# Attention step order reworked across pipeline trips, with value outputs moved to the matmul PSUM pool and a second buffer for the shared product tile

A Trainium2 kernel in Tile, reviewed for correctness before it was run.

## The reference

~~~python
import numpy as np
import jax
import jax.numpy as jnp
def _softmax(x, axis=-1):
    return jax.nn.softmax(x, axis=axis)
def _gelu(x):
    return jax.nn.gelu(x, approximate=True)
def _silu(x):
    return jax.nn.silu(x)
def _sigmoid(x):
    return jax.nn.sigmoid(x)
def _layernorm(x, axis=-1, eps=1e-5):
    m = jnp.mean(x, axis=axis, keepdims=True)
    v = jnp.var(x, axis=axis, keepdims=True)
    return (x - m) / jnp.sqrt(v + eps)
def _scatter_add(tgt, idx, src, axis=0):
    return tgt.at[idx].add(src)
def _segment_sum(src, seg, n):
    return jax.ops.segment_sum(src, seg, n)
kernel_name = 'mk_adj_preln_d2_adj_512_15693a'
def setup_inputs(seed: int = 0):
    np.random.seed(seed)
    _w = jnp.asarray
    def _rec_inputs():
        import jax
        import jax.numpy as jnp
        _gk = jax.random.key(seed)
        x = 7.22e-05 + 1 * jax.random.normal(jax.random.fold_in(_gk, 1), (128, 128, 512), jnp.float32)
        _w = (1.0 + jnp.arange(128, dtype=jnp.float32)) ** -0.5
        _w = _w / _w.mean()
        _pij = jnp.clip(0.125 * _w[:, None] * _w[None, :], 0.0, 1.0)
        _a = jax.random.uniform(jax.random.fold_in(_gk, 2), (128, 128)) < _pij
        _af = _a.astype(jnp.float32)
        adj = _af
        return x, adj
    x, adj = _rec_inputs()
    def _L0_gnn_setup():
        import jax, jax.numpy as jnp
        import numpy as np
        B, N, D = (8, 2048, 512)
        key = jax.random.key(seed)
        k1, k2, k3, k4, k5 = jax.random.split(key, 5)
        neuron_states = jax.random.normal(k1, (B, N, D), dtype=jnp.float32)
        adjacency = jax.random.randint(k2, (N, N), 0, 2).astype(jnp.float32)
        scale = 1.0 / np.sqrt(D)
        Wq = jax.random.normal(k3, (D, D), dtype=jnp.float32) * scale
        Wk = jax.random.normal(k4, (D, D), dtype=jnp.float32) * scale
        Wv = jax.random.normal(k5, (D, D), dtype=jnp.float32) * scale
        return {'neuron_states': neuron_states, 'adjacency': adjacency, 'Wq': Wq, 'Wk': Wk, 'Wv': Wv}
    _L0_gnn_all = _L0_gnn_setup()
    _L0_gnn_in = {k: v for k, v in _L0_gnn_all.items() if k in ('Wq', 'Wk', 'Wv', )}
    del _L0_gnn_all
    def _L1_gnn_setup():
        import jax, jax.numpy as jnp
        import numpy as np
        B, N, D = (4, 2048, 512)
        H, HD = (8, 64)
        key = jax.random.key(seed)
        ks = jax.random.split(key, 6)
        x = jax.random.normal(ks[0], (B, N, D), dtype=jnp.float32)
        adj = (jax.random.uniform(ks[1], (N, N)) < 0.1).astype(jnp.float32)
        adj = jnp.maximum(adj, jnp.eye(N, dtype=jnp.float32))
        s = 0.02
        Wq = jax.random.normal(ks[2], (D, H * HD), dtype=jnp.float32) * s
        Wk = jax.random.normal(ks[3], (D, H * HD), dtype=jnp.float32) * s
        Wv = jax.random.normal(ks[4], (D, H * HD), dtype=jnp.float32) * s
        bq = jnp.zeros((H * HD,), dtype=jnp.float32)
        bk = jnp.zeros((H * HD,), dtype=jnp.float32)
        bv = jnp.zeros((H * HD,), dtype=jnp.float32)
        return {'x': x, 'adj': adj, 'Wq': Wq, 'bq': bq, 'Wk': Wk, 'bk': bk, 'Wv': Wv, 'bv': bv}
    _L1_gnn_all = _L1_gnn_setup()
    _L1_gnn_in = {k: v for k, v in _L1_gnn_all.items() if k in ('Wq', 'bq', 'Wk', 'bk', 'Wv', 'bv', )}
    del _L1_gnn_all
    return {
        "x": x,
        "adj": adj,
        "L0_gnn_Wq": _L0_gnn_in["Wq"],
        "L0_gnn_Wk": _L0_gnn_in["Wk"],
        "L0_gnn_Wv": _L0_gnn_in["Wv"],
        "L1_gnn_Wq": _L1_gnn_in["Wq"],
        "L1_gnn_bq": _L1_gnn_in["bq"],
        "L1_gnn_Wk": _L1_gnn_in["Wk"],
        "L1_gnn_bk": _L1_gnn_in["bk"],
        "L1_gnn_Wv": _L1_gnn_in["Wv"],
        "L1_gnn_bv": _L1_gnn_in["bv"],
    }
def reference(x, adj, L0_gnn_Wq, L0_gnn_Wk, L0_gnn_Wv, L1_gnn_Wq, L1_gnn_bq, L1_gnn_Wk, L1_gnn_bk, L1_gnn_Wv, L1_gnn_bv):
    import jax
    import jax.numpy as jnp
    def _L0_gnn_ref(neuron_states, adjacency, Wq, Wk, Wv):
        import jax, jax.numpy as jnp
        import numpy as np
        B, N, D = (8, 2048, 512)
        q = jnp.einsum('bnd,ed->bne', neuron_states, Wq)
        k = jnp.einsum('bnd,ed->bne', neuron_states, Wk)
        v = jnp.einsum('bnd,ed->bne', neuron_states, Wv)
        rel = jnp.einsum('bnd,bmd->bnm', q, k)
        rel = adjacency.T[None, :, :] * rel
        rel = rel / jnp.linalg.norm(rel, axis=2, keepdims=True)
        return jnp.einsum('bnm,bmd->bnd', rel, v)
    def _L1_gnn_ref(x, adj, Wq, bq, Wk, bk, Wv, bv):
        import jax, jax.numpy as jnp
        import numpy as np
        B, N, D = (4, 2048, 512)
        H, HD = (8, 64)
        b, n, _ = x.shape
        q = (x @ Wq + bq).reshape(b, n, H, HD)
        k = (x @ Wk + bk).reshape(b, n, H, HD)
        v = (x @ Wv + bv).reshape(b, n, H, HD)
        scores = jnp.einsum('bihd,bjhd->bhij', q, k) / jnp.sqrt(jnp.float32(HD))
        mask = jnp.where(adj == 0, jnp.float32(-1000000000.0), jnp.float32(0.0))
        scores = scores + mask[None, None, :, :]
        weights = jax.nn.softmax(scores, axis=-1)
        out = jnp.einsum('bhij,bjhd->bihd', weights, v)
        return out.reshape(b, n, H * HD)
    h = jnp.maximum(_layernorm(x, axis=-1), 0.0)
    x = x + _L0_gnn_ref(h, adj, L0_gnn_Wq, L0_gnn_Wk, L0_gnn_Wv)
    h = jnp.maximum(_layernorm(x, axis=-1), 0.0)
    x = x + _L1_gnn_ref(h, adj, L1_gnn_Wq, L1_gnn_bq, L1_gnn_Wk, L1_gnn_bk, L1_gnn_Wv, L1_gnn_bv)
    return x
_drawn_inputs = setup_inputs
def setup_inputs(seed=0):
    import zlib
    import numpy as np
    out = dict(_drawn_inputs(seed))
    spreads = {'L1_gnn_bq': (0.0, 0.8), 'L1_gnn_bk': (0.0, 0.8), 'L1_gnn_bv': (0.0, 0.1)}
    factors = {'L1_gnn_Wq': 8.0, 'L1_gnn_Wk': 8.0}
    for name, (base, spread) in spreads.items():
        noise = np.random.default_rng([zlib.crc32(name.encode()), seed]).standard_normal(out[name].shape)
        drawn = base * np.exp(spread * noise) if base else spread * noise
        out[name] = jnp.asarray(drawn.astype(out[name].dtype))
    for name, factor in factors.items():
        out[name] = (out[name] * factor).astype(out[name].dtype)
    return out
~~~

## The kernel before

This version passed the check below.

~~~python
from contextlib import ExitStack
import concourse.bass as bass
import concourse.tile as tile
from concourse import mybir
from concourse.bass import ts
from concourse.masks import make_identity
from concourse._compat import with_exitstack
F32 = mybir.dt.float32
AF = mybir.ActivationFunctionType
ALU = mybir.AluOpType
AX = mybir.AxisListType
P = 128
G = 4
EPS = 1e-5
NEG = -1.0e9
@with_exitstack
def kernel_body(
    ctx: ExitStack,
    tc: tile.TileContext,
    x: bass.AP,
    adj: bass.AP,
    wq0: bass.AP,
    wk0: bass.AP,
    wv0: bass.AP,
    wq1: bass.AP,
    bq1: bass.AP,
    wk1: bass.AP,
    bk1: bass.AP,
    wv1: bass.AP,
    bv1: bass.AP,
    out: bass.AP,
):
    nc = tc.nc
    B, N, D = x.shape
    assert N == P and B % G == 0
    KD = D // P
    H, HD = 8, 64
    NH = KD
    NG = B // G
    HF = D // 2
    PSUM = bass.MemoryType.PSUM
    const = ctx.enter_context(tc.tile_pool(name="const", bufs=1))
    xpool = ctx.enter_context(tc.tile_pool(name="xpool", bufs=8))
    hpool = ctx.enter_context(tc.tile_pool(name="hpool", bufs=1))
    ppool = ctx.enter_context(tc.tile_pool(name="ppool", bufs=1))
    rpool = ctx.enter_context(tc.tile_pool(name="rpool", bufs=4))
    npool = ctx.enter_context(tc.tile_pool(name="npool", bufs=3))
    tpool = ctx.enter_context(tc.tile_pool(name="tpool", bufs=2))
    wpool = ctx.enter_context(tc.tile_pool(name="wpool", bufs=3))
    work = ctx.enter_context(tc.tile_pool(name="work", bufs=2))
    small = ctx.enter_context(tc.tile_pool(name="small", bufs=8))
    scratch = ctx.enter_context(
        tc.tile_pool(name="scratch", bufs=4, space=bass.MemoryType.DRAM)
    )
    ps_mm = ctx.enter_context(tc.tile_pool(name="ps_mm", bufs=4, space=PSUM))
    ps_s = ctx.enter_context(tc.tile_pool(name="ps_s", bufs=1, space=PSUM))
    ps_o = ctx.enter_context(tc.tile_pool(name="ps_o", bufs=2, space=PSUM))
    x_tiles = {}
    def load(g: int, b: int, queue):
        xb = xpool.tile([P, D], F32, tag="xb", name=f"xb_{g}_{b}")
        queue.dma_start(xb, x[g * G + b])
        x_tiles[g, b] = xb
    ident = const.tile([P, P], F32, tag="ident", name="ident")
    make_identity(nc, ident)
    ones = const.tile([P, 32], F32, tag="ones", name="ones")
    nc.vector.memset(ones, 1.0)
    mhalf = const.tile([P, G], F32, tag="mhalf", name="mhalf")
    nc.vector.memset(mhalf, -0.5)
    W11, W21, W22, T1, T2, T3, T4N = range(7)
    wc = {
        n: const.tile([P, 7, 2, HF], F32, tag=f"wc_{n}", name=f"wc_{n}") for n in ("a", "v0", "q", "k", "v1")
    }
    def sums(n: str, w12, eng):
        c = wc[n]
        eng.tensor_tensor(c[:, T1], w12, c[:, W11], ALU.subtract)
        eng.tensor_tensor(c[:, T2], c[:, W22], c[:, T1], ALU.subtract)
        eng.tensor_tensor(c[:, T3], c[:, W22], w12, ALU.subtract)
        eng.tensor_tensor(c[:, T4N], c[:, W21], c[:, T2], ALU.subtract)
    raw = {}
    for name, w, tag in (("q", wq0, "pq"), ("k", wk0, "pk"), ("v", wv0, "pv0")):
        raw[name] = ppool.tile([P, KD, D], F32, tag=tag, name=f"raw_{name}")
    for k in range(KD):
        for name, w, queue in (("q", wq0, nc.scalar), ("k", wk0, nc.sync)):
            queue.dma_start(raw[name][:, k, :], w[ts(k, P), :])
    for b in range(G):
        load(0, b, nc.sync)
    adj_sb = const.tile([P, P], F32, tag="adj", name="adj_sb")
    nc.sync.dma_start(adj_sb, adj)
    nc.sync.dma_start(raw["v"], wv0.rearrange("(k p) d -> p k d", p=P))
    mask = const.tile([P, P], F32, tag="mask", name="mask")
    bq_sb = const.tile([P, NH], F32, tag="bq", name="bq_sb")
    bk_sb = const.tile([P, NH], F32, tag="bk", name="bk_sb")
    bv_sb = const.tile([P, H * HD], F32, tag="bv", name="bv_sb")
    w12 = {}
    def place(n: str, m: int, ps, w12, copy):
        copy(wc[n][:, W11 if m < 2 else W21, m % 2, :], ps[:, 0:HF])
        copy(w12[:, m, :] if m < 2 else wc[n][:, W22, m % 2, :], ps[:, HF:D])
    def weights0(between):
        a12 = rpool.tile([P, 2, HF], F32, tag="r", name="a12")
        idle = ps_o.tile([P, P], F32, tag="po", name="idle")
        for _ in range(16):
            nc.tensor.transpose(idle, ident, ident)
        pa = [ps_mm.tile([P, D], F32, tag="mm", name=f"pa_{m}") for m in range(KD)]
        for k in range(KD):
            for m in range(KD):
                nc.tensor.matmul(
                    pa[m], lhsT=raw["q"][:, k, ts(m, P)], rhs=raw["k"][:, k, :],
                    start=(k == 0), stop=(k == KD - 1),
                )
            if k == KD - 2:
                between()
        for m in range(KD):
            place("a", m, pa[m], a12, nc.vector.tensor_copy)
        sums("a", a12, nc.vector)
    def weights_v0():
        v12 = rpool.tile([P, 2, HF], F32, tag="r", name="v12")
        for m in range(KD):
            pt = ps_mm.tile([P, KD, P], F32, tag="mm", name=f"pwv_{m}")
            for k in range(KD):
                nc.tensor.transpose(pt[:, k, :], raw["v"][:, k, ts(m, P)], ident)
            place("v0", m, pt.rearrange("p k e -> p (k e)"), v12, nc.scalar.copy)
        w12["v0"] = v12
        nc.vector.tensor_scalar(mask, adj_sb, 0.0, NEG, ALU.is_equal, ALU.mult)
    def load1():
        for name, w in (("q", wq1), ("k", wk1), ("v1", wv1)):
            wr = w.rearrange("(k p) d -> p k d", p=P)
            nc.gpsimd.dma_start(
                wc[name][:, W11 : W21 + 1].rearrange("p h k d -> p (h k) d"), wr[:, :, 0:HF]
            )
            nc.gpsimd.dma_start(wc[name][:, W22], wr[:, 2:4, HF:D])
            w12[name] = wpool.tile([P, 2, HF], F32, tag="wT", name=f"w12_{name}")
            nc.gpsimd.dma_start(w12[name], wr[:, 0:2, HF:D])
        nc.gpsimd.dma_start(bq_sb, bq1.rearrange("(e p) -> p e", p=P))
        nc.gpsimd.dma_start(bk_sb, bk1.rearrange("(e p) -> p e", p=P))
        nc.gpsimd.dma_start(bv_sb, bv1.partition_broadcast(P))
    class Weights1:
        def scale(self):
            SC = HD**-0.5
            nc.scalar.mul(wc["q"][:, 0:3], wc["q"][:, 0:3], SC)
            nc.scalar.mul(w12["q"], w12["q"], SC)
            nc.scalar.mul(bq_sb, bq_sb, SC)
        def sumw(self):
            sums("v0", w12["v0"], nc.gpsimd)
        def sumq(self):
            sums("q", w12["q"], nc.vector)
        def sumk(self):
            sums("k", w12["k"], nc.vector)
        def sumv(self):
            sums("v1", w12["v1"], nc.gpsimd)
    EN = mybir.EngineType
    TB, BK = 4, 32
    def send_blocks(src, n: int, name: str):
        f = 8 * BK // n
        d = scratch.tile([n, P, TB, f], F32, tag=f"d{n}", name=f"d_{name}")
        nc.scalar.dma_start(d.rearrange("n p j f -> p n (j f)"), src.rearrange("p n j f -> p n (j f)"))
        return d
    def fetch_blocks(d, n: int, name: str):
        u = tpool.tile([P, n * TB, 8 * BK // n], F32, tag="u", name=f"u_{name}")
        dv = d.rearrange("n (i q) j f -> j q (n i) f", q=BK)
        for j in range(TB):
            nc.sync.dma_start(u[j * BK : (j + 1) * BK], dv[j])
        return u
    class Product:
        def __init__(self, layer, n: str, dest, turned: bool, bias=None, name: str = ""):
            self.h, self.c, self.dest, self.turned = layer, wc[n], dest, turned
            self.bias, self.name, self.ps, self.r = bias, name, {}, {}
        def quarter(self, i, j):
            if self.turned:
                return self.dest[:, 2 * j : 2 * j + 2, i * HF : (i + 1) * HF]
            return self.dest[:, 2 * i : 2 * i + 2, j * HF : (j + 1) * HF]
        def mm(self, bank: str, w: int, xs, first: bool):
            if first:
                self.ps[bank] = ps_mm.tile([P, 2, HF], F32, tag="mm", name=f"{self.name}_{bank}")
            ps = self.ps[bank]
            for m in range(2):
                for k in range(2):
                    ws, xk = self.c[:, w, k, :], xs[:, k, :]
                    lhsT, rhs = (ws[:, ts(m, P)], xk) if self.turned else (xk[:, ts(m, P)], ws)
                    nc.tensor.matmul(
                        ps[:, m, :], lhsT=lhsT, rhs=rhs,
                        start=first and m == 0 and k == 0, stop=k == 1, skip_group_check=True,
                    )
            return ps
        def copy(self, to, ps, j):
            if self.bias is None:
                nc.scalar.copy(to, ps)
            elif self.turned:
                for m in range(2):
                    nc.scalar.activation(
                        to[:, m, :], ps[:, m, :], AF.Identity,
                        bias=self.bias[:, 2 * j + m : 2 * j + m + 1],
                    )
            else:
                row = self.bias[:, j * HF : (j + 1) * HF]
                nc.vector.tensor_tensor(to, ps, row[:, None, :].to_broadcast([P, 2, HF]), ALU.add)
        def keep(self, key: str, ps, j):
            self.r[key] = rpool.tile([P, 2, HF], F32, tag="r", name=f"{self.name}_{key}")
            self.copy(self.r[key], ps, j)
        def add(self, i, j, ps, key: str):
            nc.vector.tensor_tensor(self.quarter(i, j), ps, self.r.pop(key), ALU.add)
        def P1(self):
            self.keep("r1", self.mm("x", W11, self.h.x11, True), 0)
        def P2(self):
            self.add(0, 0, self.mm("y", W21, self.h.x12, True), "r1")
        def P5(self):
            self.keep("r5", self.mm("z", T1, self.h.s[0], True), 1)
        def P6(self):
            self.keep("r2", self.mm("x", T2, self.h.s[1], False), 1)
        def P3(self):
            self.add(0, 1, self.mm("z", W22, self.h.s[3], False), "r2")
        def P7(self):
            self.add(1, 1, self.mm("x", T3, self.h.s[2], False), "r5")
        def P4(self):
            self.copy(self.quarter(1, 0), self.mm("x", T4N, self.h.x22, False), 0)
    class Layer:
        n: int
        def __init__(self, g: int):
            n, self.g = self.n, g
            self.mv = small.tile([P, G, 2], F32, tag=f"mv{n}", bufs=2, name=f"mv{n}_{g}")
            self.rstd = small.tile([P, G], F32, tag=f"rstd{n}", bufs=2, name=f"rstd{n}_{g}")
            self.shift = small.tile([P, G], F32, tag=f"shift{n}", bufs=2, name=f"shift{n}_{g}")
            self.half, self.d, self.u = {}, {}, {}
        def load(self, b):
            if (self.g, b) not in x_tiles:
                load(self.g, b, nc.gpsimd)
        def stat(self, b):
            n, g = self.n, self.g
            st = small.tile([P, 6], F32, tag=f"st{n}", name=f"st{n}_{g}_{b}")
            nc.vector.bn_stats(st, x_tiles[g, b])
            nc.vector.bn_aggr(self.mv[:, b, :], st)
        def inv(self, i):
            two = slice(2 * i, 2 * i + 2)
            mean, rstd, shift = self.mv[:, two, 0], self.rstd[:, two], self.shift[:, two]
            nc.gpsimd.tensor_scalar(rstd, self.mv[:, two, 1], EPS, None, ALU.add)
            nc.gpsimd.tensor_tensor(rstd, rstd, mhalf[:, 0:2], ALU.pow)
            nc.gpsimd.tensor_scalar(shift, mean, -1.0, None, ALU.mult)
            nc.gpsimd.tensor_tensor(shift, shift, rstd, ALU.mult)
        def hn(self, i):
            n, g = self.n, self.g
            hn = npool.tile([P, 2, TB, KD, BK], F32, tag="e", name=f"hn{n}_{g}_{i}")
            for r in range(2):
                b = 2 * i + r
                nc.scalar.activation(
                    hn[:, r], x_tiles[g, b].rearrange("p (k j q) -> p j k q", j=TB, q=BK), AF.Relu,
                    bias=self.shift[:, b : b + 1], scale=self.rstd[:, b : b + 1],
                )
            self.d[i] = send_blocks(hn.rearrange("p n j k q -> p n j (k q)"), 2, f"h{n}_{g}_{i}")
        def rd(self, i):
            self.u[i] = fetch_blocks(self.d.pop(i), 2, f"h{self.n}_{self.g}_{i}")
        def T(self, i):
            half = self.half_tile(i)
            nc.vector.transpose(
                half.rearrange("p k (t i) -> p t k i", i=BK),
                self.u.pop(i).rearrange("p t (k q) -> p t k q", q=BK),
            )
        def hn_pe(self, i):
            hn = npool.tile([P, 2, KD, P], F32, tag="e", name=f"hn_{i}")
            for r in range(2):
                b = 2 * i + r
                nc.scalar.activation(
                    hn[:, r].rearrange("p k q -> p (k q)"), x_tiles[self.g, b], AF.Relu,
                    bias=self.shift[:, b : b + 1], scale=self.rstd[:, b : b + 1],
                )
            self.d[i] = hn
        def turn_pe(self, i):
            half, hn = self.half_tile(i), self.d.pop(i)
            for r in range(2):
                pt = ps_o.tile([P, KD, P], F32, tag="po", name=f"pt_{2 * i + r}")
                for k in range(KD):
                    nc.tensor.transpose(pt[:, k, :], hn[:, r, k, :], ident)
                nc.scalar.copy(half[:, :, ts(r, P)], pt)
        def half_tile(self, i):
            n, g = self.n, self.g
            half = hpool.tile([P, KD, HF], F32, tag=f"h{n}{i}", name=f"h{n}_{g}_{i}")
            self.half[i] = half
            if i == 0:
                self.x11, self.x12 = half[:, 0:2, :], half[:, 2:4, :]
            else:
                self.x21, self.x22 = half[:, 0:2, :], half[:, 2:4, :]
            return half
        def sumA(self):
            n, g = self.n, self.g
            self.s = {
                i: hpool.tile([P, 2, HF], F32, tag=f"s{n}{i}", name=f"s{n}_{g}_{i}")
                for i in ((0, 1, 2, 3) if n == 0 else (0, 1, 3))
            }
            if n:
                self.s[2] = self.x21
            nc.vector.tensor_tensor(self.s[0], self.x21, self.x22, ALU.add)
            nc.vector.tensor_tensor(self.s[1], self.s[0], self.x11, ALU.subtract)
        def sumB(self):
            nc.vector.tensor_tensor(self.s[3], self.x12, self.s[1], ALU.subtract)
            nc.vector.tensor_tensor(self.s[2], self.x11, self.x21, ALU.subtract)
        def turned(self, k, b):
            return self.half[b // 2][:, k, ts(b % 2, P)]
    class Layer0(Layer):
        n = 0
        def start(self):
            g = self.g
            self.gT = ppool.tile([P, KD, G * P], F32, tag="pgv", name=f"gT_{g}")
            self.v = ppool.tile([P, G, D], F32, tag="pv0", name=f"v0_{g}")
            self.po = {}
            self.G = Product(self, "a", self.gT, True, name=f"pg_{g}")
            self.V = Product(self, "v0", self.v, False, name=f"pv0_{g}")
        def R(self):
            pr = ps_o.tile([P, G, P], F32, tag="po", name=f"pr_{self.g}")
            for b in range(G):
                for k in range(KD):
                    nc.tensor.matmul(
                        pr[:, b, :], lhsT=self.turned(k, b), rhs=self.gT[:, k, ts(b, P)],
                        start=(k == 0), stop=(k == KD - 1),
                    )
            self.pr = pr
        def mask_rel(self):
            pr = self.pr
            self.rel = work.tile([P, G, P], F32, tag="rel", bufs=1, name=f"rel_{self.g}")
            nc.vector.tensor_tensor(
                self.rel, pr, adj_sb[:, None, :].to_broadcast([P, G, P]), ALU.mult
            )
        def square(self):
            self.sq = rpool.tile([P, G, P], F32, tag="r", name=f"sq_{self.g}")
            nc.scalar.activation(
                self.sq.rearrange("p c (b q) -> p b c q", q=BK),
                self.rel.rearrange("p b (c q) -> p b c q", q=BK),
                AF.Square,
            )
        def N(self):
            pn = self.V.ps["y"].rearrange("p m (b q) -> p (m b) q", q=BK)[:, 0:G, :]
            for c in range(TB):
                nc.tensor.matmul(
                    pn[c * BK : (c + 1) * BK, :, :], lhsT=ones, rhs=self.sq[:, c, :],
                    start=True, stop=True, skip_group_check=True,
                )
        def norms(self):
            self.rn = small.tile([P, G], F32, tag="rn", name=f"rn_{self.g}")
            sums = small.tile([P, G, BK], F32, tag="sums", bufs=1, name=f"sums_{self.g}")
            nc.vector.transpose(sums.rearrange("p b q -> p (b q)"), self.V.ps["y"].rearrange("p m h -> p (m h)")[:, 0:P])
            nc.gpsimd.tensor_tensor(self.rn, sums[:, :, 0], mhalf, ALU.pow)
        def O(self, b):
            po = ps_o.tile([P, D], F32, tag="po", name=f"po0_{self.g}_{b}")
            nc.tensor.matmul(po, lhsT=self.rel[:, b, :], rhs=self.v[:, b, :], start=True, stop=True)
            self.po[b] = po
        def xO(self, b):
            po = self.po.pop(b)
            xb = x_tiles[self.g, b]
            nc.vector.scalar_tensor_tensor(xb, po, self.rn[:, b : b + 1], xb, ALU.mult, ALU.add)
    class Layer1(Layer):
        n = 1
        def start(self):
            g = self.g
            self.qT = ppool.tile([P, NH, G * P], F32, tag="pq", name=f"qT_{g}")
            self.kT = ppool.tile([P, NH, G * P], F32, tag="pk", name=f"kT_{g}")
            self.Q = Product(self, "q", self.qT, True, bq_sb, name=f"pq_{g}")
            self.K = Product(self, "k", self.kT, True, bk_sb, name=f"pk_{g}")
            self.rs, self.wT, self.ps, self.nmax, self.po, self.e = {}, {}, {}, {}, {}, {}
            self.half_s = {}
            self.dw, self.uw, self.total, self.do, self.uo = {}, {}, {}, {}, {}
        def sto(self, i):
            for b in range(2 * i, 2 * i + 2):
                nc.sync.dma_start(out[self.g * G + b], x_tiles.pop((self.g, b)))
        def start_v(self):
            self.v = ppool.tile([P, G, D], F32, tag="pgv", name=f"v1_{self.g}")
            self.V = Product(self, "v1", self.v, False, bv_sb, name=f"pv1_{self.g}")
        def S(self, b):
            g = self.g
            if b == 1 or (b == 3 and g == NG - 1):
                half = [ps_o.tile([P, NH, P], F32, tag="po", name=f"pso_{g}_{r}") for r in range(2)]
            else:
                pss = ps_s.tile([P, 2, NH, P], F32, tag="ps", name=f"pss_{g}_{b}")
                half = [pss[:, r] for r in range(2)]
                self.ps[b] = pss.rearrange("p r k j -> p (r k) j")
            self.half_s[b] = half
            for k in range(NH):
                for r in range(2):
                    rows = slice(r * HD, (r + 1) * HD)
                    nc.tensor.matmul(
                        half[r][:, k, :],
                        lhsT=self.qT[rows, k, ts(b, P)], rhs=self.kT[rows, k, ts(b, P)],
                        start=True, stop=True,
                    )
        def mk(self, b):
            self.add_mask(b)
            self.mx(b)
        def add_mask(self, b):
            sc = self.ps[b]
            nc.vector.tensor_tensor(sc, sc, mask[:, None, :].to_broadcast([P, H, P]), ALU.add)
        def mx(self, b):
            g, sc = self.g, self.ps[b]
            self.nmax[b] = small.tile([P, H], F32, tag="nmax", bufs=2, name=f"nmax_{g}_{b}")
            nc.vector.tensor_reduce(self.nmax[b], sc, AX.X, ALU.max, negate=True)
        def ex(self, b):
            g, sc, nmax = self.g, self.ps.pop(b), self.nmax.pop(b)
            self.total[b] = small.tile([P, H], F32, tag="total", bufs=4, name=f"total_{g}_{b}")
            e = npool.tile([P, TB, H, BK], F32, tag="e", name=f"e_{g}_{b}")
            for i in range(H):
                nc.scalar.activation(
                    e[:, :, i, :], sc[:, i, :].rearrange("p (j q) -> p j q", q=BK), AF.Exp,
                    bias=nmax[:, i : i + 1], accum_out=self.total[b][:, i : i + 1],
                )
            self.dw[b] = send_blocks(e.rearrange("p j h q -> p (j h q)").rearrange(
                "p (n j f) -> p n j f", n=1, j=TB), 1, f"w_{g}_{b}")
        def wr(self, b):
            self.uw[b] = fetch_blocks(self.dw.pop(b), 1, f"w_{self.g}_{b}")
        def wt(self, b):
            g = self.g
            self.rs[b] = small.tile([P, H], F32, tag="rs", bufs=8, name=f"rs_{g}_{b}")
            nc.vector.reciprocal(self.rs[b], self.total.pop(b))
            self.wT[b] = wpool.tile([P, H, P], F32, tag="wT", name=f"wT_{g}_{b}")
            nc.vector.transpose(
                self.wT[b].rearrange("p h (t i) -> p t h i", i=BK),
                self.uw.pop(b).rearrange("p t (h q) -> p t h q", q=BK),
            )
        def ex_h(self, b, r):
            g, sc, nmax = self.g, self.half_s[b][r], self.nmax[b]
            if r == 0:
                self.total[b] = small.tile([P, H], F32, tag="total", bufs=4, name=f"total_{g}_{b}")
                self.e[b] = npool.tile([P, TB, H, BK], F32, tag="e", name=f"e_{g}_{b}")
            e = self.e[b]
            for k in range(NH):
                i = r * NH + k
                nc.scalar.activation(
                    e[:, :, i, :], sc[:, k, :].rearrange("p (j q) -> p j q", q=BK), AF.Exp,
                    bias=nmax[:, i : i + 1], accum_out=self.total[b][:, i : i + 1],
                )
            if r == 1:
                self.dw[b] = send_blocks(self.e.pop(b).rearrange("p j h q -> p (j h q)").rearrange(
                    "p (n j f) -> p n j f", n=1, j=TB), 1, f"w_{g}_{b}")
        def exC(self, b):
            self.ex_h(b, 0)
        def exD(self, b):
            self.ex_h(b, 1)
        def mk_r(self, b, r):
            sc = self.half_s[b][r]
            nc.vector.tensor_tensor(sc, sc, mask[:, None, :].to_broadcast([P, NH, P]), ALU.add)
            if r == 0:
                self.nmax[b] = small.tile([P, H], F32, tag="nmax", bufs=2, name=f"nmax_{self.g}_{b}")
            nc.vector.tensor_reduce(
                self.nmax[b][:, r * NH : (r + 1) * NH], sc, AX.X, ALU.max, negate=True
            )
        def ex_r(self, b, r):
            g, sc, nmax = self.g, self.half_s[b][r], self.nmax[b]
            if r == 0:
                self.total[b] = small.tile([P, H], F32, tag="total", bufs=4, name=f"total_{g}_{b}")
                self.e[b] = npool.tile([P, H, P], F32, tag="e", name=f"en_{g}_{b}")
            for i in range(r * NH, (r + 1) * NH):
                nc.scalar.activation(
                    self.e[b][:, i, :], sc[:, i - r * NH, :], AF.Exp,
                    bias=nmax[:, i : i + 1], accum_out=self.total[b][:, i : i + 1],
                )
        def tw(self, b):
            g = self.g
            self.wT[b] = wpool.tile([P, H, P], F32, tag="wT", name=f"wT_{g}_{b}")
            for r in range(2):
                pt = ps_mm.tile([P, NH, P], F32, tag="mm", name=f"pw_{g}_{b}_{r}")
                for k in range(NH):
                    nc.tensor.transpose(pt[:, k, :], self.e[b][:, r * NH + k, :], ident)
                nc.scalar.copy(self.wT[b][:, r * NH : (r + 1) * NH, :], pt)
            self.rs[b] = small.tile([P, H], F32, tag="rs", bufs=8, name=f"rs_{g}_{b}")
            nc.vector.reciprocal(self.rs[b], self.total.pop(b))
        def An(self, b):
            wT, self.po[b] = self.wT.pop(b), []
            parts = 2 if b == G - 1 else 1
            n = NH // parts
            for t in range(parts):
                pool, tag = (ps_mm, "mm") if b % 2 else (ps_o, "po")
                po = pool.tile([P, 2 * n * HD], F32, tag=tag, name=f"pn1_{self.g}_{b}_{t}")
                for k in range(n):
                    for r in range(2):
                        i = 2 * (t * n + k) + r
                        nc.tensor.matmul(
                            po[:, ts(2 * k + r, HD)], lhsT=wT[:, r * NH + t * n + k, :],
                            rhs=self.v[:, b, ts(i, HD)], start=True, stop=True,
                        )
                self.po[b].append(po)
        def fin(self, b):
            g, xb, rs, pos = self.g, x_tiles.pop((self.g, b)), self.rs.pop(b), self.po.pop(b)
            o = work.tile([P, D], F32, tag="o", name=f"o_{g}_{b}")
            n = NH // len(pos)
            for t, po in enumerate(pos):
                cols = slice(2 * t * n * HD, 2 * (t + 1) * n * HD)
                nc.vector.tensor_tensor(
                    o[:, cols].rearrange("p (k r d) -> p k r d", k=n, r=2),
                    po.rearrange("p (k r d) -> p k r d", k=n, r=2),
                    rs.rearrange("p (r k) -> p k r", r=2)[:, t * n : (t + 1) * n, :, None].to_broadcast(
                        [P, n, 2, HD]
                    ),
                    ALU.mult,
                )
                (nc.vector if b >= G - 2 else nc.gpsimd).tensor_tensor(
                    xb[:, cols], xb[:, cols], o[:, cols], ALU.add
                )
                (nc.scalar if b == G - 2 else nc.sync).dma_start(out[g * G + b][:, cols], xb[:, cols])
        def mkA(self, b):
            self.mk_r(b, 0)
        def mkB(self, b):
            self.mk_r(b, 1)
        def exA(self, b):
            self.ex_r(b, 0)
        def exB(self, b):
            self.ex_r(b, 1)
        def A(self, i):
            for b in range(2 * i, 2 * i + 2):
                wT = self.wT.pop(b)
                po = ps_o.tile([P, NH, P], F32, tag="po", name=f"po1_{self.g}_{b}")
                for k in range(NH):
                    for r in range(2):
                        nc.tensor.matmul(
                            po[r * HD : (r + 1) * HD, k, :],
                            lhsT=self.v[:, b, ts(2 * k + r, HD)], rhs=wT[:, r * NH + k, :],
                            start=True, stop=True,
                        )
                self.po[b] = po
        def oc(self, i):
            g = self.g
            oT = npool.tile([P, 2, TB, NH, BK], F32, tag="e", name=f"oT_{g}_{i}")
            for n in range(2):
                nc.scalar.copy(oT[:, n], self.po.pop(2 * i + n).rearrange("p k (j q) -> p j k q", q=BK))
            self.do[i] = send_blocks(oT.rearrange("p n j k q -> p n j (k q)"), 2, f"o_{g}_{i}")
        def rdo(self, i):
            self.uo[i] = fetch_blocks(self.do.pop(i), 2, f"o_{self.g}_{i}")
        def ot(self, i):
            g, u = self.g, self.uo.pop(i)
            for n in range(2):
                b = 2 * i + n
                o = work.tile([P, NH, TB, BK], F32, tag="o", name=f"o_{g}_{b}")
                nc.vector.transpose(
                    o.rearrange("p k t q -> p t k q"),
                    u[:, n * TB : (n + 1) * TB].rearrange("p t (k q) -> p t k q", q=BK),
                )
                heads = o.rearrange("p k t q -> p k (t q)").rearrange("p k (r d) -> p k r d", r=2)
                nc.vector.tensor_tensor(
                    heads, heads,
                    self.rs.pop(b).rearrange("p (r k) -> p k r", r=2)[:, :, :, None].to_broadcast(
                        [P, NH, 2, HD]
                    ),
                    ALU.mult,
                )
                nc.gpsimd.dma_start(out[g * G + b], o.rearrange("p k t q -> p (k t q)"), accum_op=ALU.add)
    FIRST = """
        m.sumA m.sumB m.start f.stat0 f.stat1 f.inv0 m.G.P1 m.G.P2 f.stat2 f.stat3 f.inv1 w.sumw m.G.P5 f.hn0 f.rd0 m.G.P6
        w.scale m.G.P3 m.V.P1 f.hn1 f.rd1 w.sumv m.G.P7 m.V.P2 w.sumq m.G.P4 m.V.P5
        m.R m.mask_rel m.square f.T0 m.V.P6 m.V.P3 m.N m.norms m.V.P7 m.O0 m.xO0 m.O1 m.xO1 n.stat0 n.stat1
        n.inv0 m.V.P4 n.hn0 n.rd0 f.T1 f.start f.G.P1 f.sumA m.O2 m.xO2 m.O3 m.xO3 n.stat2 n.stat3 n.inv1
        f.G.P5 f.sumB f.G.P6 n.hn1 n.rd1 f.G.P3 f.G.P7 n.T0 f.G.P2 f.G.P4 w.sumk n.T1 n.start
    """.split()
    SECOND = """
        l.Q.P1 l.sumA l.Q.P2 l.sumB l.K.P1 l.K.P2 l.Q.P5 l.Q.P6 l.sto0 l.sto1 f.load0 f.load1 l.Q.P3 l.K.P5 l.K.P6 l.Q.P7
        l.K.P3 l.K.P7 l.S0 l.mk0 f.load2 f.load3 l.Q.P4 l.K.P4 l.ex0 l.wr0 m.V.P1 f.stat0 f.stat1 f.inv0
        m.V.P2 m.V.P5 m.R m.mask_rel m.square f.stat2 f.stat3 f.inv1 m.V.P6 l.S1 m.N l.S2 l.mkA1 m.norms l.exC1
        l.mkB1 l.exD1 l.wr1 l.wt0 m.V.P3 l.add_mask2 m.V.P7 m.O0 m.xO0 m.O1 m.xO1 n.stat0 n.stat1 n.inv0
        m.V.P4 l.mx2 n.hn0 n.rd0 l.exC2 l.exD2 l.wr2 l.start_v l.V.P1 m.O2 m.xO2 m.O3 m.xO3 n.stat2 n.stat3 n.inv1
        l.V.P2 l.wt1 l.V.P5 n.hn1 n.rd1 l.V.P6
        l.V.P3 n.T0 l.V.P7 l.S3 l.A0 l.mk3 l.oc0 l.wt2 l.V.P4 l.ex3 n.T1 n.start
    """.split()
    ORDER = """
        l.Q.P1 p.rdo0 l.sumA l.Q.P2 p.wr3 m.hn0 l.sumB l.K.P1 m.rd0 l.K.P2 p.ot0 l.Q.P5 l.Q.P6 m.hn1 m.rd1
        l.sto0 l.sto1 l.Q.P3 l.Q.P7 p.wt3 m.T0 l.K.P5 l.K.P6 l.Q.P4 f.load0 f.load1 l.K.P3
        l.K.P7 m.T1 m.sumA m.sumB m.start m.G.P1 l.K.P4 m.G.P2 l.S0 p.A1 l.mk0 p.oc1 p.rdo1 m.G.P5 m.G.P6
        l.ex0 l.wr0 m.G.P3 m.V.P1 m.G.P7 p.ot1 m.V.P2 f.stat0 f.stat1 f.inv0 m.G.P4 m.V.P5
        l.wt0 f.load2 f.load3 m.R m.mask_rel m.square m.V.P6 l.S1 m.N l.S2 l.mkA1 m.norms l.exC1 l.mkB1 l.exD1
        l.wr1 m.V.P3 l.add_mask2 m.V.P7 m.O0 m.xO0 m.O1 m.xO1 n.stat0 n.stat1 n.inv0 m.V.P4 l.mx2
        n.hn0 n.rd0 l.exC2 l.exD2 l.wr2 l.start_v l.V.P1 m.O2 m.xO2 m.O3 m.xO3 n.stat2 n.stat3 n.inv1
        l.V.P2 l.wt1 l.V.P5 n.hn1 n.rd1 l.V.P6 f.stat2 f.stat3 f.inv1
        l.V.P3 n.T0 l.V.P7 l.S3 l.A0 l.mk3 l.oc0 l.wt2 l.V.P4 l.ex3 n.T1 n.start
    """.split()
    LAST = """
        l.Q.P1 p.rdo0 l.sumA l.Q.P2 p.wr3 l.sumB l.K.P1 l.K.P2 p.ot0 l.Q.P5 l.Q.P6 l.Q.P3 p.wt3 l.K.P5 l.K.P6
        p.A1 p.oc1 p.rdo1 l.K.P3 l.Q.P7 l.S0 l.mk0 l.K.P7 l.ex0 l.wr0 l.Q.P4 p.ot1 l.K.P4 l.S1 l.mkA1 l.exC1
        l.start_v l.V.P1 l.mkB1 l.exD1 l.wr1 l.V.P2 l.wt0 l.V.P5 l.S2 l.S3 l.add_mask2 l.V.P6 l.mx2 l.exA2 l.exB2
        l.mkA3 l.exA3 l.V.P3 l.V.P7 l.tw2 l.wt1 l.mkB3 l.exB3 l.V.P4 l.An0 l.fin0 l.An1 l.fin1 l.tw3 l.An2 l.fin2
        l.An3 l.fin3
    """.split()
    def run(order, **who):
        for step in order:
            name, *path = step.split(".")
            at = who.get(name)
            if at is None:
                continue
            if len(path) == 2:
                getattr(getattr(at, path[0]), path[1])()
            elif path[0][-1].isdigit():
                getattr(at, path[0][:-1])(int(path[0][-1]))
            else:
                getattr(at, path[0])()
    with tc.manual_schedule(engines={EN.PE, EN.SP, EN.Pool, EN.DVE, EN.Activation}):
        p, l, m = None, None, Layer0(0)
        for b in range(G):
            m.stat(b)
        m.inv(0)
        m.inv(1)
        for b in range(G):
            load(1, b, nc.gpsimd)
        load1()
        m.hn_pe(0)
        m.hn_pe(1)
        f = Layer0(1)
        weights0(lambda: m.turn_pe(0))
        m.turn_pe(1)
        weights_v0()
        for g in range(NG):
            n = Layer1(g)
            if g:
                f = Layer0(g + 1) if g + 1 < NG else None
            run((FIRST, SECOND, ORDER)[min(g, 2)], p=p, l=l, m=m, n=n, f=f, w=Weights1())
            p, l, m = l, n, f
        run(LAST, p=p, l=l)
_INS = [
    "x", "adj", "L0_gnn_Wq", "L0_gnn_Wk", "L0_gnn_Wv",
    "L1_gnn_Wq", "L1_gnn_bq", "L1_gnn_Wk", "L1_gnn_bk", "L1_gnn_Wv", "L1_gnn_bv",
]
def kernel(**inputs):
    import numpy as _np
    import concourse.bacc as _bacc
    import concourse.tile as _tile
    from concourse import mybir as _mybir
    from concourse.bass_utils import run_bass_kernel_spmd as _run
    nc = _bacc.Bacc("TRN2", target_bir_lowering=False, num_devices=1)
    arrays, args = {}, []
    for name in _INS:
        a = _np.ascontiguousarray(inputs[name])
        arrays[f"in_{name}_dram"] = a
        args.append(
            nc.dram_tensor(f"in_{name}_dram", a.shape, _mybir.dt.from_np(a.dtype), kind="ExternalInput").ap()
        )
    shape = inputs["x"].shape
    out = nc.dram_tensor("out_0_dram", shape, _mybir.dt.float32, kind="ExternalOutput").ap()
    with _tile.TileContext(nc) as tc:
        kernel_body(tc, *args, out)
    r = _run(nc, [arrays], core_ids=[0])
    return r.results[0]["out_0_dram"]
~~~

## The change

The change rebalances the software pipeline of the two GNN layers. Batch 3's softmax now spills into the next trip, the layer-0 value product is reordered around the norm computation, and score work starts later, so that ScalarE and VectorE have fewer stalls. Value-weighted outputs go to the `mm` PSUM banks because the `po` banks are busier, and `pgv` gets two buffers so that the next `gT` can be written while the previous layer-1 values are still read.

~~~diff
--- before.py
+++ after.py
@@ -296,9 +296,9 @@
     class Layer0(Layer):
         n = 0
         def start(self):
             g = self.g
-            self.gT = ppool.tile([P, KD, G * P], F32, tag="pgv", name=f"gT_{g}")
+            self.gT = ppool.tile([P, KD, G * P], F32, tag="pgv", bufs=2, name=f"gT_{g}")
             self.v = ppool.tile([P, G, D], F32, tag="pv0", name=f"v0_{g}")
             self.po = {}
             self.G = Product(self, "a", self.gT, True, name=f"pg_{g}")
             self.V = Product(self, "v0", self.v, False, name=f"pv0_{g}")
@@ -358,9 +358,9 @@
         def sto(self, i):
             for b in range(2 * i, 2 * i + 2):
                 nc.sync.dma_start(out[self.g * G + b], x_tiles.pop((self.g, b)))
         def start_v(self):
-            self.v = ppool.tile([P, G, D], F32, tag="pgv", name=f"v1_{self.g}")
+            self.v = ppool.tile([P, G, D], F32, tag="pgv", bufs=2, name=f"v1_{self.g}")
             self.V = Product(self, "v1", self.v, False, bv_sb, name=f"pv1_{self.g}")
         def S(self, b):
             g = self.g
             if b == 1 or (b == 3 and g == NG - 1):
@@ -498,11 +498,12 @@
             self.ex_r(b, 0)
         def exB(self, b):
             self.ex_r(b, 1)
         def A(self, i):
+            pool, tag = (ps_o, "po") if i and self.g == NG - 2 else (ps_mm, "mm")
             for b in range(2 * i, 2 * i + 2):
                 wT = self.wT.pop(b)
-                po = ps_o.tile([P, NH, P], F32, tag="po", name=f"po1_{self.g}_{b}")
+                po = pool.tile([P, NH, P], F32, tag=tag, name=f"po1_{self.g}_{b}")
                 for k in range(NH):
                     for r in range(2):
                         nc.tensor.matmul(
                             po[r * HD : (r + 1) * HD, k, :],
@@ -544,30 +545,29 @@
         f.G.P5 f.sumB f.G.P6 n.hn1 n.rd1 f.G.P3 f.G.P7 n.T0 f.G.P2 f.G.P4 w.sumk n.T1 n.start
     """.split()
     SECOND = """
         l.Q.P1 l.sumA l.Q.P2 l.sumB l.K.P1 l.K.P2 l.Q.P5 l.Q.P6 l.sto0 l.sto1 f.load0 f.load1 l.Q.P3 l.K.P5 l.K.P6 l.Q.P7
-        l.K.P3 l.K.P7 l.S0 l.mk0 f.load2 f.load3 l.Q.P4 l.K.P4 l.ex0 l.wr0 m.V.P1 f.stat0 f.stat1 f.inv0
-        m.V.P2 m.V.P5 m.R m.mask_rel m.square f.stat2 f.stat3 f.inv1 m.V.P6 l.S1 m.N l.S2 l.mkA1 m.norms l.exC1
-        l.mkB1 l.exD1 l.wr1 l.wt0 m.V.P3 l.add_mask2 m.V.P7 m.O0 m.xO0 m.O1 m.xO1 n.stat0 n.stat1 n.inv0
-        m.V.P4 l.mx2 n.hn0 n.rd0 l.exC2 l.exD2 l.wr2 l.start_v l.V.P1 m.O2 m.xO2 m.O3 m.xO3 n.stat2 n.stat3 n.inv1
-        l.V.P2 l.wt1 l.V.P5 n.hn1 n.rd1 l.V.P6
-        l.V.P3 n.T0 l.V.P7 l.S3 l.A0 l.mk3 l.oc0 l.wt2 l.V.P4 l.ex3 n.T1 n.start
+        l.K.P3 l.K.P7 f.load2 f.load3 l.Q.P4 l.K.P4 m.V.P1 f.stat0 f.stat1 f.inv0
+        m.V.P2 m.V.P6 m.R m.mask_rel m.square f.stat2 f.stat3 f.inv1
+        l.S0 l.S1 m.N l.mkA1 m.norms m.V.P5 l.exC1 l.mkB1 m.V.P7 l.exD1 l.wr1 l.add_mask0 m.V.P3 l.mx0
+        m.V.P4 l.ex0 l.wr0 m.O0 m.xO0 m.O1 m.xO1 n.stat0 n.stat1 n.inv0 n.hn0 l.start_v l.V.P1 m.O2 m.xO2 m.O3 m.xO3
+        n.stat2 n.stat3 n.inv1 l.V.P2 l.wt1 n.rd0 l.V.P5 n.hn1 l.wt0 n.rd1 l.V.P6
+        l.V.P3 n.T0 l.V.P7 l.S2 l.S3 l.A0 l.mk2 l.oc0 l.rdo0 l.V.P4 l.exC2 l.exD2 l.wr2 n.T1 n.start
     """.split()
     ORDER = """
-        l.Q.P1 p.rdo0 l.sumA l.Q.P2 p.wr3 m.hn0 l.sumB l.K.P1 m.rd0 l.K.P2 p.ot0 l.Q.P5 l.Q.P6 m.hn1 m.rd1
-        l.sto0 l.sto1 l.Q.P3 l.Q.P7 p.wt3 m.T0 l.K.P5 l.K.P6 l.Q.P4 f.load0 f.load1 l.K.P3
-        l.K.P7 m.T1 m.sumA m.sumB m.start m.G.P1 l.K.P4 m.G.P2 l.S0 p.A1 l.mk0 p.oc1 p.rdo1 m.G.P5 m.G.P6
-        l.ex0 l.wr0 m.G.P3 m.V.P1 m.G.P7 p.ot1 m.V.P2 f.stat0 f.stat1 f.inv0 m.G.P4 m.V.P5
-        l.wt0 f.load2 f.load3 m.R m.mask_rel m.square m.V.P6 l.S1 m.N l.S2 l.mkA1 m.norms l.exC1 l.mkB1 l.exD1
-        l.wr1 m.V.P3 l.add_mask2 m.V.P7 m.O0 m.xO0 m.O1 m.xO1 n.stat0 n.stat1 n.inv0 m.V.P4 l.mx2
-        n.hn0 n.rd0 l.exC2 l.exD2 l.wr2 l.start_v l.V.P1 m.O2 m.xO2 m.O3 m.xO3 n.stat2 n.stat3 n.inv1
-        l.V.P2 l.wt1 l.V.P5 n.hn1 n.rd1 l.V.P6 f.stat2 f.stat3 f.inv1
-        l.V.P3 n.T0 l.V.P7 l.S3 l.A0 l.mk3 l.oc0 l.wt2 l.V.P4 l.ex3 n.T1 n.start
+        l.Q.P1 p.mkA3 l.sumA m.hn0 l.Q.P2 p.mkB3 p.exC3 l.K.P1 l.sumB m.rd0 p.exD3 p.wr3 l.K.P2 p.ot0 l.Q.P5 p.wt2 l.Q.P6
+        m.hn1 m.rd1 l.sto0 l.sto1 l.Q.P3 l.Q.P7 m.T0 l.K.P5 l.K.P6 p.wt3 l.Q.P4 f.load0 f.load1 l.K.P3
+        l.K.P7 m.T1 m.sumA m.sumB m.start m.G.P1 l.K.P4 m.G.P2 f.load2 f.load3 m.V.P1 m.G.P5 m.G.P6
+        m.G.P3 f.stat0 f.stat1 f.inv0 m.G.P7 m.V.P2 f.stat2 f.stat3 f.inv1 m.G.P4 m.V.P6 m.R m.mask_rel p.A1 m.square
+        l.S0 p.oc1 p.rdo1 l.S1 m.N l.mkA1 m.norms m.V.P5 l.exC1 l.mkB1 m.V.P7 l.exD1 l.wr1 l.add_mask0 m.V.P3 l.mx0
+        m.V.P4 l.ex0 l.wr0 m.O0 m.xO0 m.O1 m.xO1 n.stat0 n.stat1 n.inv0 n.hn0 p.ot1 l.start_v l.V.P1 m.O2 m.xO2 m.O3 m.xO3
+        n.stat2 n.stat3 n.inv1 l.V.P2 l.wt1 n.rd0 l.V.P5 n.hn1 l.wt0 n.rd1 l.V.P6
+        l.V.P3 n.T0 l.V.P7 l.S2 l.S3 l.A0 l.mk2 l.oc0 l.rdo0 l.V.P4 l.exC2 l.exD2 l.wr2 n.T1 n.start
     """.split()
     LAST = """
-        l.Q.P1 p.rdo0 l.sumA l.Q.P2 p.wr3 l.sumB l.K.P1 l.K.P2 p.ot0 l.Q.P5 l.Q.P6 l.Q.P3 p.wt3 l.K.P5 l.K.P6
-        p.A1 p.oc1 p.rdo1 l.K.P3 l.Q.P7 l.S0 l.mk0 l.K.P7 l.ex0 l.wr0 l.Q.P4 p.ot1 l.K.P4 l.S1 l.mkA1 l.exC1
-        l.start_v l.V.P1 l.mkB1 l.exD1 l.wr1 l.V.P2 l.wt0 l.V.P5 l.S2 l.S3 l.add_mask2 l.V.P6 l.mx2 l.exA2 l.exB2
+        l.Q.P1 l.sumA l.Q.P2 p.mkA3 l.sumB l.K.P1 p.exC3 p.mkB3 l.K.P2 p.exD3 p.wr3 p.ot0 l.Q.P5 l.Q.P6 p.wt2 l.Q.P3
+        l.K.P5 l.K.P6 l.K.P3 p.wt3 l.Q.P7 p.A1 l.S0 p.oc1 p.rdo1 l.mk0 l.K.P7 l.ex0 l.wr0 l.Q.P4 p.ot1 l.K.P4 l.S1 l.mkA1 l.exC1
+        l.start_v l.V.P1 l.mkB1 l.exD1 l.wr1 l.V.P2 l.wt0 l.V.P5 l.S2 l.S3 l.add_mask2 l.mx2 l.exA2 l.exB2 l.V.P6
         l.mkA3 l.exA3 l.V.P3 l.V.P7 l.tw2 l.wt1 l.mkB3 l.exB3 l.V.P4 l.An0 l.fin0 l.An1 l.fin1 l.tw3 l.An2 l.fin2
         l.An3 l.fin3
     """.split()
     def run(order, **who):
~~~

## The check

The check is the build for the chip, then a run in the instruction-level simulator with its race detector on. The run must end, and the outputs must be finite and agree with the reference within bounds. The ways it can end:

A. it passes
B. a data race: two accesses to the same memory (SBUF, PSUM or DRAM) that nothing orders, a PSUM bank conflict among them
C. a semaphore race: a wait that different increments can meet, or an increment or clear that is not ordered with a wait and can change what the wait sees
D. deadlock or hang: instructions wait on each other for ever, whether the build finds the cycle, the simulator stops, or the run times out
E. NaN or inf turns up in an output or on the way
F. wrong values: finite, but they differ from the reference by more than the check allows
G. a read of memory that was never written or still holds another tile's data, or an access out of bounds
H. the build refuses the kernel: no space, an operand or instruction that the hardware rules do not allow, or a check of the builder such as low-precision accumulation
I. the chip stops the program with an error

## The review, before the run

All five engines sit in `tc.manual_schedule`, so each is taken to run its instructions in code order. The main risk is therefore a cycle through a pool slot.

**SBUF space.** `pgv` with `bufs=2` adds 8192 B per partition. The pools now hold:

| Pool | Bytes per partition |
|---|---|
| const | 75488 |
| xpool | 16384 |
| hpool | 30720 |
| ppool | 40960 |
| rpool | 8192 |
| npool | 12288 |
| tpool | 8192 |
| wpool | 12288 |
| work | 6144 |
| small | about 2112 |

The sum is about 212768 B. The Trainium skill's SBUF page gives about 208 KiB usable, which is 212992 B. It fits only narrowly, so some doubt remains.

**PSUM space.** `ps_mm` takes 4 banks, `ps_s` takes one slot of 2 banks, and `ps_o` takes 2. All 8 banks are used, so no pool has a spare slot.

**Reordered V product.** The layer-0 order is now P1, P2, P6, P5, P7, P3, P4.
- Bank x accumulates P1, P6, P7, P4, and bank z accumulates P5, P3.
- `r5` is kept before P7 pops it, and `r2` before P3 pops it. The values are unchanged.
- `N` overwrites bank y only after P2's add has read it. Safe.

**`pgv` lifetimes.** `gT_2` is written while `v1_0` waits for `p.A1`. `v1_1` starts after that `A1`. Two slots suffice.

**`u` slots (2).** The fetch order is rdo0, wr2, rd0, wr3, rd1, rdo1, wr1, wr0, rd0, rd1. The reads on VectorE come in the same order: ot0, wt2, T0, wt3, T1, ot1, wt1, wt0, T0, T1. No cycle.

**x tiles and `out`.** `sto` precedes the loads that reuse its slots, and it precedes the accumulating DMAs of `ot`. Safe.

**`mm` slots.** At `l.A0`, bank x of `l.V` is live and y and z have been read. Two more tiles fit in four slots.

**Score banks.** This place deserves the least trust. `S` still reads `if b == 1 or (b == 3 and g == NG - 1):`. For every g below 31, batches 0, 2 and 3 therefore use `ps_s`, tag `ps`, with one slot.

Both `SECOND` and `ORDER` now contain `l.S2 l.S3 l.A0 l.mk2 l.oc0 l.rdo0 l.V.P4 l.exC2 l.exD2`. Engine by engine:
- TensorE runs S2, S3, A0, V.P4.
- VectorE runs the mask and maximum of batch 2.
- ScalarE runs the two copies of `oc0` and its send, then `exC2` and `exD2`.

`pss_2` takes the only slot. The first write of `pss_3` in `l.S3` must wait until `pss_2` is released. Its last readers are the Exp activations of `exC2` and `exD2`.

On ScalarE those come after `oc0`. `oc0` reads the tiles that `A0` writes, and `A0` is behind `S3` on TensorE. The circle is:

S3 waits for exD2, which is behind oc0, which waits for A0, which is behind S3.

Nothing else breaks it:
- `mk2` can run on VectorE, but it does not free the tile.
- Moving `A` to `mm` frees A0 from `po` but does not take it out of TensorE's queue behind S3.
- The second `pgv` buffer is unrelated.

The old text placed `l.exC2 l.exD2` well before `l.S3`, so the slot was free in time. `LAST` has `l.S2 l.S3` side by side as well, but there g is 31 and S3 takes the two `po` banks.

The new order reads as though batch 3 had its own banks on every trip: `A0` leaves `po`, and `mkA3`, `mkB3`, `exC3` and `exD3` treat the halves separately. The condition in `S` does not give it those banks. The cycle first appears in `SECOND`, with l of group 0, and the builder's slot scheduling should find it before any simulation.

**Numerics and uninitialised reads.** The softmax order per batch is intact. `mkA3` allocates `nmax`, and `exC3` reads only the columns written by then. No new NaN source.

Chances: A 5%, B 1%, C 1%, D 87%, E 0.5%, F 1.5%, G 1%, H 2.5%, I 0.5%.

Forecast: D.

## The result

The version deadlocked.

~~~text
DeadlockException: Deadlock detected!
Tile pss_0_3_969 (needed by I-970, InstMatmult from kernel.py::376) is waiting for a slot of tag 'ps' of pool 'ps_s' (bufs=1); all of that tag's slots are held by pss_0_2_960.
If the tiles on a line above must be live at the same time, raise bufs= for their tag or give some of them another tag.
  line 627, in kernel: with _tile.TileContext(nc) as tc:
~~~

## The repair

A later version passed the same check. Against the failing version:

~~~diff
--- before.py
+++ after.py
@@ -363,7 +363,7 @@
             self.V = Product(self, "v1", self.v, False, bv_sb, name=f"pv1_{self.g}")
         def S(self, b):
             g = self.g
-            if b == 1 or (b == 3 and g == NG - 1):
+            if b % 2:
                 half = [ps_o.tile([P, NH, P], F32, tag="po", name=f"pso_{g}_{r}") for r in range(2)]
             else:
                 pss = ps_s.tile([P, 2, NH, P], F32, tag="ps", name=f"pss_{g}_{b}")
~~~

## Why

**Code order.** The tile names carry group and batch: `name=f"pss_{g}_{b}"`. So `pss_0_2` and `pss_0_3` belong to group 0, whose scores are computed in `SECOND`, where `l` is `Layer1(0)`. Its last line contains `l.S2 l.S3 l.A0 l.mk2 l.oc0 l.rdo0 l.V.P4 l.exC2 l.exD2`. The holder `pss_0_2` is first written in `l.S2`. The waiter `pss_0_3` is first written in the very next step, `l.S3`.

**The single slot.** In the failing version `S` gives separate banks only under `if b == 1 or (b == 3 and g == NG - 1):`. With `NG` = 32, batch 3 of group 0 fails that test and takes tag `ps` of `ps_s`, as batch 2 did. That pool has `bufs=1`, so `pss_0_3` needs `pss_0_2` to be released.

**The circle.** The last readers of `pss_0_2` are the Exp activations of `exC2` and `exD2` on ScalarE. Ahead of them in ScalarE's order stands `oc0`, which copies the two tiles that `A0` writes. `A0` is on TensorE, behind `S3`. So:

- `S3` waits for `exD2` to free the slot.
- `exD2` is behind `oc0`.
- `oc0` waits for `A0`.
- `A0` is behind `S3`.

`mk2` on VectorE can run, because it needs nothing that TensorE does after `S2`, but it does not free the tile. The tool's line gives the first link: `pss_0_3_969` waits for `ps`, and all its slots are held by `pss_0_2_960`.

The earlier version also gave batch 3 the `ps` slot, but there `l.exC2 l.exD2` stood well before `l.S3`, with no `oc0` between `S2` and them. The change put `S2` and `S3` side by side and moved the Exps behind `oc0`, without giving batch 3 other banks. `ORDER` ends with the same sequence of steps. `LAST` also has `l.S2 l.S3` together, but for group 31 the old condition already held.

**The repair.** The one changed line, `if b % 2:`, sends batch 3 of every group to two `po` tiles of `ps_o`. It alters only batch 3 of groups 0 to 30. `S3` then no longer needs `pss_0_2`, so TensorE reaches `A0`, `oc0` runs, and the Exps of batch 2 follow. The dependency itself is gone, so this is a cure.

The `po` slots are available in order. Before `S3` they were last taken by `m.O2` and `m.O3`, which `m.xO2` and `m.xO3` read earlier. The next `po` user in `ORDER` is `m.R`, after `p.exD3`. No step of the new lists needs `self.ps[3]`, since `mkA3`, `mkB3`, `exC3`, `exD3` and, in `LAST`, `exA3` and `exB3` all use `half_s`.

The message's advice to raise `bufs` does not fit as the pools stand. One `ps` tile is 4096 bytes per partition, two banks, and the pools already use 4 + 2 + 2 = 8 banks. Placing `l.exC2 l.exD2` before `l.oc0` should also break the circle, at the cost of TensorE waiting in `S3`; not run.

**Lines that stay.** The `bufs=2` on `pgv`, the pool choice in `A` and the reordered `m.V` steps stay in the version that passed.

**Not settled.** The message names the waiter, the holder and the slot they contend for; the other links are read from the code, on the basis that `manual_schedule` keeps each listed engine in code order.

## On a chip

The build stopped, so no program reached a chip. If this order were issued with the same waits, TensorE and ScalarE would wait on each other for ever, the kind of unsatisfiable dependency that the Trainium skill's "Debugging Trainium Hangs" page gives as a cause of hangs. If the slot wait were dropped instead, the code shows that `S3` would overwrite batch 2's scores before `exC2` and `exD2` had read them.

## The review in hindsight

The review was right in letter, place and cause. The deciding step was to evaluate the unchanged condition in `S` against the new order: "For every g below 31, batches 0, 2 and 3 therefore use `ps_s`, tag `ps`, with one slot." It then listed each engine's own queue and found `oc0` ahead of `exC2` on ScalarE and `A0` behind `S3` on TensorE.

Two further points were borne out. It placed the first failure in `SECOND` with group 0, which the names `pss_0_3` and `pss_0_2` confirm. It also observed that the order "reads as though batch 3 had its own banks on every trip", which is what the repair provides.

Its narrow SBUF sum was left as a small doubt. The repaired version keeps the same SBUF tiles and passed, so that doubt is closed.

## What to carry to other kernels

When steps of a hand-ordered schedule move, re-read the unchanged code that picks the pool and tag for each step. If two tiles of a one-slot tag become neighbours, find the last reader of the first and list everything ahead of that reader on its engine. If any of it needs work that the second tile's writer holds back on its own engine, the order deadlocks. Count the banks before following advice to raise `bufs`, because PSUM may already be full.
